# A change to a kernel

A Trainium2 kernel in raw Bass. Each change is traced through the code before it is run; then its result is given, and at the end why.

## The inputs

From the reference program:

~~~python
kernel_name = 'mk_cond_seq_d2_seqx_r2_1e7950'
~~~

The reference program's inputs, by name, type and shape:

~~~text
x: float32 [32, 128, 512]
cond_2048: float32 [32, 1024]
mask_BxS_ff1: float32 [32, 128]
mask_BxSx1_fk1: float32 [32, 128, 1]
L0_cond_norm_w: float32 [512]
L0_cond_norm_b: float32 [512]
L0_cond_q_w: float32 [512, 512]
L0_cond_q_b: float32 [512]
L0_cond_k_w: float32 [512, 512]
L0_cond_k_b: float32 [512]
L0_cond_v_w: float32 [512, 512]
L0_cond_v_b: float32 [512]
L0_cond_emb_w: float32 [1024, 1024]
L0_cond_emb_b: float32 [1024]
L0_cond_sb_norm_w: float32 [512]
L0_cond_sb_norm_b: float32 [512]
L0_cond_out_w: float32 [512, 512]
L0_cond_out_b: float32 [512]
L1_cond_ln_w: float32 [512]
L1_cond_ln_b: float32 [512]
L1_cond_Wq: float32 [512, 512]
L1_cond_bq: float32 [512]
L1_cond_Wk: float32 [512, 512]
L1_cond_bk: float32 [512]
L1_cond_Wv: float32 [512, 512]
L1_cond_bv: float32 [512]
L1_cond_W_emb: float32 [1024, 1024]
L1_cond_b_emb: float32 [1024]
L1_cond_ln2_w: float32 [512]
L1_cond_ln2_b: float32 [512]
L1_cond_W_out: float32 [512, 512]
L1_cond_b_out: float32 [512]
~~~

## The kernel

This version passes the check below. Parts that the changes do not touch are left out, as marked.

~~~python
from contextlib import ExitStack
import concourse.bass as bass
from concourse import mybir
F32 = mybir.dt.float32
F32R = mybir.dt.float32r
ALU = mybir.AluOpType
ACT = mybir.ActivationFunctionType
AX = mybir.AxisListType
P = 128
GROUP = 2
EPS = 1e-5
MASKED = -1000000.0
# ... lines 13 to 31 left out
def build(nc, t, out):
    B, T, D = t["x"].shape
    TE = t["cond_2048"].shape[1]
    C = D // P
    KE = TE // P
    N = GROUP * P
    G = B // GROUP
    assert T == P and B % (2 * GROUP) == 0 and 4 * B == P
    layers = [
        dict(H=16, nw=t["L0_cond_norm_w"], nb=t["L0_cond_norm_b"],
# ... lines 42 to 45 left out
        dict(H=8, nw=t["L1_cond_ln_w"], nb=t["L1_cond_ln_b"],
# ... lines 47 to 51 left out
    H0, H1 = layers[0]["H"], layers[1]["H"]
    DH0, DH1 = D // H0, D // H1
    HC0 = P // DH0
    WQ, WK, WV, WO = range(4)
    mask_bias = [nc.dram_tensor(f"mask_bias{l}", [B, P], F32, kind="Internal").ap() for l in range(2)]
    middle = nc.dram_tensor("between_layers", [B, T, D], F32, kind="Internal").ap()
    with ExitStack() as ctx:
# ... lines 59 to 69 left out
        place = [{j: j for j in range(4)}, {WK: WQ, WV: WK, WQ: WV, WO: WO}]
# ... lines 71 to 111 left out
        raw = [{j: [halves[1 + j][:, i] for i in range(2)] for j in (WQ, WK, WV)},
               {j: [halves[r][:, i] for i in range(2)] for j, r in ((WK, 1), (WV, 2), (WQ, 1), (WO, 3))}]
        raw[0][WO] = [q_t[:, 1, :].rearrange("p (c n) -> p c n", c=C // 2), v_s[:, 1]]
        cond_rows = v_s[0:B, 0].rearrange("p a b -> p (a b)")
        tanh_rows = z_s[0:B].rearrange("p a n -> p (a n)")
        silu_rows = yn[0:B].rearrange("p a n -> p (a n)")
        mask_rows = [z_a[0:B, l * P:(l + 1) * P] for l in range(2)]
        mask_tmp = [z_a[0:B, 2 * P:4 * P], th[0:B, 0:2 * P]]
        emb_rooms = room[:, 1:3, :].rearrange("p r (k n) -> p (r k) n", k=2)
        emb_prob = prob[:].rearrange("p a h n -> p (a h n)").rearrange("p (k n) -> p k n", k=4)
        emb_w = [[emb_prob[:, k] for k in range(4)] + [emb_rooms[:, k] for k in range(4)],
                 [emb_rooms[:, k % 4] for k in range(KE)]]
# ... lines 124 to 136 stand in the diff
        k_tok = [per_seq[:, b, :] for b in range(GROUP)]
        q_feat = [per_seq[:, GROUP + b, :] for b in range(GROUP)]
        kv_blocks = [per_seq[:, 2 * GROUP + b, :] for b in range(GROUP)]
        k_max = sb("k_max", [P, 2, 2 * GROUP])
        k_sum = sb("k_sum", [P, 2, 2, 2 * GROUP])
        k_rec = sb("k_rec", [P, 2, 2, 2 * GROUP])
        q_max = sb("q_max", [P, H1])
        q_sum = sb("q_sum", [P, H1])
        q_rec = sb("q_rec", [P, 2, GROUP, H1])
        rec0 = sb("rec0", [P, 2, H0])
        once = sem("once")
# ... lines 148 to 150 left out
        mask_in, mask_cut, mask_saved, mask_pe, mask_ready = (
# ... lines 152 to 161 left out
        TURN = {(0, WQ): 1, (0, WK): 2, (0, WV): 3, (1, WK): 4, (1, WV): 5, (1, WQ): 6}
# ... lines 163 to 169 left out
        s = stages("stats aggr rstd_a rstd_b neg_mean xn_full xn_turned xt_high xt_low "
                   "ka_pe kb_pe ka_out kb_out v_pe v_add v_mask mask_now qk_pe pv "
                   "y_norm stats2 aggr2 rstd2_a rstd2_b neg_mean2 yn_full h_pe z_a_full z_full tanh_full s_full "
                   "s_high s_low o_pe o_out res_full y_pe")
# ... lines 174 to 213 left out
        def _(sp):
# ... lines 215 to 245 left out
            def load_mask(f, b):
                sp.wait_ge(mask_saved, 16)
                sp.wait_ge(*done(s["masked3"], f + (b - 2)))
                at = f + b
                row = mask_bias[0][at.const:at.const + 1, :] if at.reg is None else mask_bias[0][bass.ds(at.value(), 1), :]
                sp.dma_start(mask_row[:, b, :], row.broadcast_to([P, P])).then_inc(s["mask_row_in"][b].sem, 16)
# ... lines 252 to 258 left out
            def load_back(l, k, b):
                sp.wait_ge(*landed(s["stored"], k + (-GROUP), b))
                sp.dma_start(x_res[:, b, :], sequence(src[l], k + (b - B * l))).then_inc(s["res_in"][b].sem, 16)
            def store(l, at, b, buf=x_out):
                sp.wait_ge(*done(s["o_out"], at))
                sp.dma_start(sequence(dst[l], at + (-B * l)), buf[:, b, :]).then_inc(s["stored"][b].sem, 16)
            def start():
                load_front(0, pair(0))
                load_norm(0)
                load_weight(0, WQ)
                load_weight(0, WK)
                load_wide(0, WV, VALUE_BIAS[0])
                load_col(0, QB, WQ, par_in[0])
# ... lines 272 to 277 left out
                load_wide(0, WO, OUT_BIAS[0])
# ... lines 279 to 281 left out
                load_weight(0, WO)
                load_emb(0, range(4))
                for j in (WQ, WK):
# ... lines 285 to 288 left out
                sp.dma_start(mask_bias[0], mask_tmp[0][:, P:2 * P]).then_inc(mask_saved, 16)
                for b in range(GROUP):
                    load_mask(pair(0), b)
                load_norm(1)
                for i, name in ((W2, "w2"), (B2, "b2"), (KB, WK)):
                    load_col(1, i, name, par_in[1])
                load_wide(1, WQ, QUERY_BIAS)
                load_wide(1, WV, VALUE_BIAS[1])
                load_wide(1, WO, OUT_BIAS[1])
                sp.wait_ge(mask_cut, 4)
                sp.dma_start(mask_bias[1], mask_tmp[1][:, P:2 * P]).then_inc(mask_saved, 16)
                sp.wait_ge(bias_sum_pe, 3)
# ... lines 301 to 322 stand in the diff
                    load_weight(1, WV)
                if i == G - 2:
                    sp.wait_ge(mask_saved, 32)
                    load_mask_pair(n)
                    sp.wait_ge(bias_pe, TURN[1, WK])
                    sp.wait_ge(w_split[1][WK], 1)
# ... lines 329 to 351 stand in the diff
                    store(1, k + (b - GROUP), b)
                    load_back(1, k, b)
                for at, buf in ((k, x_out), (f, x_in)):
                    for b in range(GROUP):
                        store(1, at + b, b, buf)
            start()
            steps(sp, step0, (0,))
            loop(sp, step0, *LOOPS[0])
            steps(sp, step0, (G - 3, G - 2))
            steps(sp, step_mixed, (G - 1,))
            steps(sp, step1, (G, G + 1))
# ... lines 363 to 369 left out
        def _(pool):
# ... lines 371 to 392 left out
            def norm1(n, b):
                pool.wait_ge(*landed(s["x_in_full"], n, b))
                rsqrt_norm(b, 0, "aggr", "rstd_a", "rstd_b", "neg_mean", "xn_full",
                           x_in[:, b, :], xn[:, b, :], n + b, "xn_turned")
# ... lines 397 to 409 left out
            def add_shift(k, b):
                pool.wait_ge(*done(s["z_a_full"], k + b))
                pool.wait_ge(*done(s["s_full"], k + (b - 2)))
                pool.tensor_tensor(chunks(z_s[:, b, :]), chunks(z_a[:]), film_of(0, 1, k + b), ALU.add
                                   ).then_inc(s["z_full"].sem, 1)
            def residual(l, k, b, buf=x_res):
                if buf is x_res:
                    pool.wait_ge(*landed(s["res_in"], k, b))
                else:
                    pool.wait_ge(*done(s["xn_full"], k + b))
                    pool.wait_ge(*done(s["stats"], k + b))
                pool.tensor_tensor(buf[:, b, :], buf[:, b, :], wide[:, OUT_BIAS[l], :], ALU.add
                                   ).then_inc(s["res_full"].sem, 1)
            def start():
                for b in range(GROUP):
                    norm1(pair(0), b)
                for b in range(GROUP):
                    norm1(pair(1), b)
                pool.wait_ge(mask_ready, 1)
# ... lines 429 to 453 stand in the diff
                residual(1, k, 0)
                norm1(n, 1)
                norm2(k, 0)
                v_mask(f, slot, 0)
                norm2(k, 1)
                residual(1, k, 1)
                v_mask(f, slot, 1)
            def drain(k, f):
                residual(1, k, 0)
                norm2(k, 0)
                v_mask(f, 1, 0)
                norm2(k, 1)
                residual(1, k, 1)
                v_mask(f, 1, 1)
                residual(1, f, 0, x_in)
                residual(1, f, 1, x_in)
# ... lines 470 to 480 left out
        def _(act):
            act.wait_ge(consts, 1)
            def high_part(l, j, some=range(C)):
                act.wait_ge(w_in[l][j], 32)
                act.wait_ge(norm_in[l], 16 * 2)
                if l == 1:
                    act.wait_ge(*done(s[{WK: "pb_pe", WV: "kb_pe", WQ: "v_pe", WO: "o_pe"}[j]], LAST0))
                for c in some:
                    a = raw[l][j][c // 2][:, c % 2]
                    if j == WO:
# ... lines 491 to 500 left out
            def xt_high(n, slot, b):
                act.wait_ge(*done(s["xn_turned"], n + b))
                act.activation(xt_hi[:, slot, :, b * P:(b + 1) * P], chunks(bank[FIRST["X"][b]][:]), ACT.Copy
                               ).then_inc(s["xt_high"].sem, 1)
            def q_out(f, slot, pair):
                act.wait_ge(*done(s["pa_pe" if pair == 0 else "pb_pe"], f))
                act.wait_ge(*done(s["qk_pe"], f + (-GROUP - 1)))
                from_bank = bank[FIRST["Q"][pair]][:].rearrange("p (c n) -> p c n", c=2)
# ... lines 509 to 513 left out
            def k_out(f, slot, pair):
                act.wait_ge(*done(s["ka_pe" if pair == 0 else "kb_pe"], f))
                act.wait_ge(*done(s["qk_pe"], f + (-GROUP - 1)))
                from_bank = bank[FIRST["K"][pair]][:].rearrange("p (c n) -> p c n", c=2)
# ... lines 518 to 522 left out
            def exps(k, b, some):
                act.wait_ge(*done(s["rec"], k + (b - 2)))
                for g in some:
                    act.wait_ge(*done(s[f"neg{g}"], k + b))
                    for c in range(C):
                        i, h = C * g + c, HC0 * c + g
                        last = act.activation(prob[:, b, i, :], prob[:, b, i, :], ACT.Exp, bias=neg_max[:, b, i:i + 1],
                                              accum_out=row_sum[:, b, h:h + 1])
                    last.then_inc(s[f"exp{g}"].sem, 1)
            def prob_turned(k, b, some):
                act.wait_ge(*done(s["pv"], k + (b - 1)))
                for g in some:
                    act.wait_ge(*done(s[f"pt_pe{g}"], k + b))
                    act.activation(prob_t[:, g, :], bank[FIRST["PT"][g % 2]][:], ACT.Copy).then_inc(s[f"pt_out{g}"].sem, 1)
            def y_t_out(k, b):
                act.wait_ge(*done(s["pv"], k + b))
                act.wait_ge(*done(s["y_pe"], k + (b - 1)))
                act.activation(y_t[:], bank[FIRST["PV"][b]][:], ACT.Copy).then_inc(s["pv_out"].sem, 1)
            def film1(k, b, bk=SECOND):
# ... lines 542 to 544 left out
                for c in range(C):
                    scale, shift = (film_ab[:, 1, i, c, at.const:at.const + 1] if at.reg is None
                                    else film_ab[:, 1, i, c, bass.ds(at.value(), 1)] for i in range(2))
                    last = act.activation(z_s[:, b, c * P:(c + 1) * P], bank[bk["H"][b]][:, c * P:(c + 1) * P],
                                          ACT.Identity, bias=shift, scale=scale)
                last.then_inc(s["z_full"].sem, 1)
            def tanh(k, b):
                act.wait_ge(*done(s["z_full"], k + b))
                act.wait_ge(*done(s["s_low"], k + (b - 1)))
                act.wait_ge(*done(s["s_high"], k + (b - 1)))
                act.activation(th[:], z_s[:, b, :], ACT.Tanh, scale=0.5).then_inc(s["tanh_full"].sem, 1)
            def s_high(k, b):
                act.wait_ge(*done(s["s_full"], k + b))
                act.wait_ge(*done(s["o_pe"], k + (b - 2)))
                act.activation(s_hi[:, b, :], s_s[:], ACT.Copy).then_inc(s["s_high"].sem, 1)
# ... lines 560 to 579 left out
            def start():
                f = pair(0)
                high_part(0, WQ, (0, 1))
                xt_high(f, 0, 0)
                high_part(0, WQ, (2, 3))
                xt_high(f, 0, 1)
                bias_part_out(0, WQ, 2)
                high_part(0, WK)
                act.wait_ge(bias_dve, 1)
                q_out(f, 0, 0)
                bias_part_out(0, WK, 3)
                high_part(0, WV)
                act.wait_ge(cond_in, 16)
                act.activation(tanh_rows, cond_rows, ACT.Tanh, scale=0.5).then_inc(cond_act, 1)
                q_out(f, 0, 1)
                bias_part_out(0, WV, 2)
                high_part(0, WO)
                act.wait_ge(bias_dve, 2)
                k_out(f, 0, 0)
                k_out(f, 0, 1)
# ... lines 600 to 610 stand in the diff
                q_out(f, slot, 0)
                prob_turned(k, 0, (0,))
# ... lines 613 to 618 stand in the diff
                prob_turned(k, 0, (3,))
                exps(k, 1, (1,))
                if i == G - 3:
                    bias_part_out(1, WK, 6)
                y_t_out(k, 0)
                k_out(f, slot, 0)
                prob_turned(k, 1, (0,))
                exps(k, 1, (2,))
                prob_turned(k, 1, (1,))
                exps(k, 1, (3,))
                k_out(f, slot, 1)
                if i == G - 2:
                    bias_part_out(1, WV, 6)
                    high_part(1, WK, (0, 1))
                prob_turned(k, 1, (2, 3))
# ... lines 634 to 656 stand in the diff
                exps(k, 1, (1,))
                bias_part_out(1, WQ, 1)
                y_t_out(k, 0)
                prob_turned(k, 1, (0,))
                exps(k, 1, (2,))
                prob_turned(k, 1, (1,))
                exps(k, 1, (3,))
# ... lines 664 to 672 stand in the diff
                q_exps(f, slot, 0)
                q_exps(f, slot, 1)
            def step1(i, n, f, k, late, slot):
                kt_out(k, 0)
                if i == G:
                    tanh(late + (-1), 1)
                qt_out(k, 0)
                kt_out(k, 1)
                if i != G:
                    q_exps(k, 1 - slot, 1)
                s_high(late + (-1), 1)
# ... lines 684 to 686 left out
                if i == G:
                    high_part(1, WO)
                    act.wait_ge(film_dve, 6)
                film1(k, 0)
                tanh(k, 0)
                q_exps(f, slot, 0)
                s_high(k, 0)
                film1(k, 1)
                xt_high(n, 1 - slot, 0)
                xt_high(n, 1 - slot, 1)
                tanh(k, 1)
            def drain(k, f):
# ... lines 699 to 702 left out
                s_high(k + (-GROUP), 1)
# ... lines 704 to 708 left out
                tanh(k, 0)
                kt_out(f, 0, DRAIN)
                kt_out(f, 1, DRAIN)
                s_high(k, 0)
                film1(k, 1)
                qt_out(f, 0, DRAIN)
                tanh(k, 1)
                q_exps(f, 1, 1)
                qt_out(f, 1, DRAIN)
                s_high(k, 1)
                for b in range(GROUP):
                    film1(f, b, DRAIN)
                    tanh(f, b)
                    s_high(f, b)
# ... lines 723 to 731 left out
        def _(dve):
# ... lines 733 to 743 left out
            def low_part(l, j, some=range(C)):
                for c in some:
                    dve.wait_ge(w_high[l][j], c + 1)
                    last = dve.scalar_tensor_tensor(out=lo[l][j][:, c], in0=raw[l][j][c // 2][:, c % 2],
                                                    scalar=0.5 if j == WO else col[:, l, NW, c:c + 1],
                                                    in1=hi[l][j][:, c].bitcast(F32), op0=ALU.mult, op1=ALU.subtract)
                if C - 1 in some:
                    last.then_inc(w_split[l][j], 1)
# ... lines 752 to 759 left out
            def embed_sum(l, part, b):
# ... lines 761 to 773 left out
            def film(l, b):
                per_col = lambda i: col[:, l, i, :].rearrange("p (c o) -> p c o", o=1).broadcast_to([P, C, B])
                scale, shift = (bank[b][:, i * C * B:(i + 1) * C * B].rearrange("p (c b) -> p c b", b=B) for i in range(2))
                dve.wait_ge(film_pe, l + 1)
                dve.wait_ge(par_in[l], PARS[l])
                for i, p in enumerate((W2, B2)):
                    dve.scalar_tensor_tensor(out=film_ab[:, l, i], in0=scale, scalar=1.0, in1=per_col(p),
                                             op0=ALU.add, op1=ALU.mult).then_inc(film_dve, 1)
                dve.wait_ge(film_dve, 3 * l + 2)
                dve.tensor_tensor(film_ab[:, l, 1], film_ab[:, l, 1], shift, ALU.add).then_inc(film_dve, 1)
# ... lines 784 to 790 left out
            def stats1(n, b):
                dve.wait_ge(*landed(s["x_in_full"], n, b))
                moments(0, b, x_in[:, b, :], "stats", "aggr", n + b)
            def xt_low(n, slot, b):
                dve.wait_ge(*done(s["xt_high"], n + b))
                hs = xt_hi[:, slot, :, b * P:(b + 1) * P]
                dve.tensor_tensor(xt_lo[:, slot, :, b * P:(b + 1) * P], chunks(bank[FIRST["X"][b]][:]), hs.bitcast(F32),
                                  ALU.subtract).then_inc(s["xt_low"].sem, 1)
            def softmax(k, b, some):
                if 0 in some:
                    dve.wait_ge(*landed(s["mask_row_in"], k, b))
                row = mask_row[:, b, :].rearrange("p (o n) -> p o n", o=1).broadcast_to([P, HC0, P])
                for c in some:
                    heads = slice(HC0 * c, HC0 * (c + 1))
                    dve.wait_ge(*done(s["qk_pe"], k + b))
                    dve.wait_ge(*done(s[f"pt_pe{c}"], k + (b - 2)))
                    dve.tensor_tensor(prob[:, b, heads, :], bank[c][:].rearrange("p (r n) -> p r n", r=HC0), row,
                                      ALU.add).then_inc(s[f"masked{c}"].sem, 1)
                    dve.wait_ge(*done(s[f"masked{c}"], k + b))
                    dve.tensor_reduce(neg_max[:, b, heads], prob[:, b, heads, :], AX.X, ALU.max, negate=True
                                      ).then_inc(s[f"neg{c}"].sem, 1)
# ... lines 812 to 815 left out
            def v_add(l, bk, f, slot, b):
                dve.wait_ge(*done(s["v_pe"], f + b))
                dve.wait_ge(*done(s["pv"], f + (b - 2 * GROUP)))
                dve.tensor_tensor(v_s[:, slot, b, :], bank[bk["V"][b]][:], wide[:, VALUE_BIAS[l], :], ALU.add
                                  ).then_inc(s["v_add"].sem, 1)
            def y_norm(l, k, kslot, b, bk=SECOND):
# ... lines 822 to 824 left out
                if l == 0:
                    dve.wait_ge(*done(s["rec"], k + b))
                    yb, h, rc = bank[FIRST["Y"][b]], H0, rec0[:, b, :]
                else:
                    dve.wait_ge(*done(s["qrec"], k + b))
                    yb, h, rc = bank[bk["Y"][b]], H1, q_rec[:, kslot, b, :]
                hv = lambda ap: ap.rearrange("p (h e) -> p h e", h=h)
                dve.tensor_tensor(hv(y_s[:]), hv(yb[:]),
                                  rc.rearrange("p (h o) -> p h o", o=1).broadcast_to([P, h, D // h]),
                                  ALU.mult).then_inc(s["y_norm"].sem, 1)
                dve.wait_ge(*done(s["y_norm"], k + b))
                moments(1, b, y_s[:], "stats2", "aggr2", k + b)
            def film_scale(k, b):
                dve.wait_ge(*done(s["h_pe"], k + b))
                dve.wait_ge(*done(s["z_full"], k + (b - 1)))
                dve.tensor_tensor(chunks(z_a[:]), chunks(bank[FIRST["H"][b]][:]), film_of(0, 0, k + b),
                                  ALU.mult).then_inc(s["z_a_full"].sem, 1)
            def silu(k, b):
                dve.wait_ge(*done(s["tanh_full"], k + b))
                dve.wait_ge(*done(s["s_high"], k + (b - 1)))
                dve.wait_ge(*done(s["s_low"], k + (b - 1)))
                dve.scalar_tensor_tensor(out=s_s[:], in0=th[:], scalar=1.0, in1=z_s[:, b, :],
                                         op0=ALU.add, op1=ALU.mult).then_inc(s["s_full"].sem, 1)
            def s_low_part(k, b):
                dve.wait_ge(*done(s["s_high"], k + b))
                dve.wait_ge(*done(s["o_pe"], k + (b - 2)))
                dve.tensor_tensor(s_lo[:, b, :], s_s[:], s_hi[:, b, :].bitcast(F32), ALU.subtract
                                  ).then_inc(s["s_low"].sem, 1)
            def output(bk, at, b, buf=x_res):
                dve.wait_ge(*done(s["o_pe"], at + b))
                dve.wait_ge(*done(s["res_full"], at + b))
                dve.tensor_tensor(buf[:, b, :], bank[bk["O"][b]][:], buf[:, b, :], ALU.add
                                  ).then_inc(s["o_out"].sem, 1)
            def k_soft(f, slot, pair):
# ... lines 859 to 863 left out
                from_bank = bank[SECOND["K"][pair]][:].rearrange("p (c n) -> p c n", c=2)
# ... lines 865 to 872 left out
                dve.tensor_reduce(k_max[:, pair, :], k_exp[:, slot, pair * D:(pair + 1) * D].rearrange("p (g n) -> p g n", n=P),
                                  AX.X, ALU.max, negate=True).then_inc(s[f"kmax{pair}"].sem, GROUP)
# ... lines 875 to 880 left out
            def q_add(bk, f, b):
                dve.wait_ge(*done(s["q_pe"], f + b))
                dve.wait_ge(*done(s["qsub"], f + (b - 1)))
                dve.tensor_tensor(q_tmp[:], bank[bk["Q"][b]][:], wide[:, QUERY_BIAS, :], ALU.add).then_inc(s["q_add"].sem, 1)
            def q_soft(f, slot, b):
                dve.wait_ge(*done(s["q_add"], f + b))
                qv = q_tmp[:].rearrange("p (h e) -> p h e", h=H1)
                dve.tensor_reduce(q_max[:], qv, AX.X, ALU.max).then_inc(s["qmax"].sem, 1)
# ... lines 889 to 894 left out
            def q_sums(f, slot, b):
                dve.wait_ge(*done(s["qexp"], f + b))
                dve.wait_ge(*done(s["qrec"], f + (b - 1)))
                dve.tensor_reduce(q_sum[:], q_exp[:, slot, b, :].rearrange("p (h e) -> p h e", h=H1), AX.X, ALU.add
                                  ).then_inc(s["qsum"].sem, 1)
                dve.wait_ge(*done(s["qsum"], f + b))
                dve.wait_ge(*done(s["y_norm"], f + (b - 2 * GROUP)))
# ... lines 902 to 912 left out
            def start():
                f = pair(0)
                for b in range(GROUP):
                    stats1(f, b)
                spread_norm_b(0)
                low_part(0, WQ, (0, 1))
                xt_low(f, 0, 0)
                low_part(0, WQ, (2, 3))
                xt_low(f, 0, 1)
                low_part(0, WK)
                bias_col(0, WQ, QB, 5)
                cut_mask(0)
                low_part(0, WV)
                for b in range(GROUP):
                    stats1(pair(1), b)
# ... lines 928 to 932 left out
                dve.tensor_copy(mask_col[:], bank[4][:, 0:2 * B]).then_inc(mask_ready, 1)
                low_part(0, WO)
                dve.wait_ge(cond_pe, 1)
                dve.tensor_scalar(silu_cond.rearrange("p k b -> p (k b)"), bank[2][:, 0:KE * B], 0.5, None, ALU.mult
                                  ).then_inc(cond_dve, 1)
                bias_wide(0, WV, VALUE_BIAS[0], 5)
                dve.wait_ge(bias_dve, TURN[0, WV])
                v_add(0, FIRST, f, 0, 0)
                cut_mask(1)
                v_add(0, FIRST, f, 0, 1)
                for b in range(GROUP):
# ... lines 944 to 972 stand in the diff
                    embed_sum(1, 1, 6)
# ... lines 974 to 1037 stand in the diff
                else:
                    output(SECOND, late + (-1), 0)
                q_sums(k, 1 - slot, 0)
                q_sums(k, 1 - slot, 1)
                kv_out(k, 1 - slot, 0)
                k_soft(f, slot, 0)
                stats1(n, 0)
                output(LAST_OUT if i == G else SECOND, late + (-1), 1)
                stats1(n, 1)
                k_soft(f, slot, 1)
                y_norm(1, k, 1 - slot, 0)
                kv_out(k, 1 - slot, 1)
                v_add(1, SECOND, f, slot, 0)
                y_norm(1, k, 1 - slot, 1)
                k_inverse(f, slot)
                if i == G:
                    low_part(1, WO)
                q_add(SECOND, f, 0)
                q_soft(f, slot, 0)
                silu(k, 0)
                v_add(1, SECOND, f, slot, 1)
                s_low_part(k, 0)
                q_add(SECOND, f, 1)
                xt_low(n, 1 - slot, 0)
                xt_low(n, 1 - slot, 1)
                q_soft(f, slot, 1)
                silu(k, 1)
                s_low_part(k, 1)
            def drain(k, f):
                output(LATE, k + (-GROUP), 0)
# ... lines 1068 to 1072 left out
                y_norm(1, k, 0, 0)
                kv_out(k, 0, 1)
                v_add(1, DRAIN, f, 1, 0)
                y_norm(1, k, 0, 1)
# ... lines 1077 to 1079 left out
                output(LATE, k + (-GROUP), 1)
                q_sums(f, 1, 0)
                v_add(1, DRAIN, f, 1, 1)
                silu(k, 0)
                s_low_part(k, 0)
# ... lines 1085 to 1088 left out
                y_norm(1, f, 1, 0, DRAIN)
                silu(k, 1)
                s_low_part(k, 1)
                q_sums(f, 1, 1)
                y_norm(1, f, 1, 1, DRAIN)
                output(LATER, k, 0)
                silu(f, 0)
                s_low_part(f, 0)
                output(LATER, k, 1)
                silu(f, 1)
                s_low_part(f, 1)
                output(DRAIN, f, 0, x_in)
                output(DRAIN, f, 1, x_in)
# ... lines 1102 to 1110 left out
        def _(pe):
            pe.wait_ge(consts, 1)
            before = {}
            def claim(b, *those):
                for sm, at in before.get(b, ()):
                    pe.wait_ge(*done(sm, at))
                before[b] = those
            def recount(reg, shift):
                for b, those in before.items():
                    before[b] = tuple((sm, At(reg, at.const + shift)) for sm, at in those)
            def times(signal, n):
                return Stage(signal), At(None, n - 1)
            def need(l, j):
                pe.wait_ge(w_split[l][j], 1)
            def bias_part(l, j, b):
                claim(b, times(bias_act, TURN[l, j]))
                pe.wait_ge(spread, l + 1)
                pe.wait_ge(w_in[l][j], 32)
                for c in range(C):
                    last = pe.matmul(bank[b][32 * c:32 * (c + 1), :], norm_b_32[:, c, :], raw[l][j][c // 2][:, c % 2],
                                     start=True, stop=True, tile_position=(0, 32 * c))
                last.then_inc(bias_pe, 1)
            def bias_sum(l, j, b, as_column):
                n = TURN[l, j]
                claim(b, times(bias_dve, n))
# ... lines 1136 to 1144 left out
            def embed(l, some, b, sums):
                claim(b, times(emb_dve, sums))
# ... lines 1147 to 1155 left out
            def film(l, b):
                claim(b, times(film_dve, 3 * (l + 1)))
                pe.wait_ge(emb_dve, EMB_SUMS[2 * l])
                for k in range(2 * C):
                    last = pe.matmul(bank[b][:, k * B:(k + 1) * B], emb_sum[l][:, (k % C) * P:(k % C + 1) * P],
                                     pick[:, (k // C) * B:(k // C + 1) * B], start=True, stop=True)
                last.then_inc(film_pe, 1)
            def turn(n, b):
                claim(FIRST["X"][b], (s["xt_low"], n + b))
                pe.wait_ge(*done(s["xn_full"], n + b))
                for c in range(C):
                    last = pe.transpose(bank[FIRST["X"][b]][:, c * P:(c + 1) * P], xn[:, b, c * P:(c + 1) * P], ident[:])
# ... lines 1168 to 1172 left out
            def project(l, f, slot, w, pair, to, sm, reader):
                claim(to, (s[reader], f))
                pe.wait_ge(*done(s["xt_low"], f + (GROUP - 1)))
# ... lines 1176 to 1182 left out
            def project_rows(l, f, slot, b, w, to, sm, reader):
                claim(to, (s[reader], f + b))
# ... lines 1185 to 1188 left out
            def queries0(f, slot, pair):
                project(0, f, slot, WQ, pair, FIRST["Q"][pair], ("pa_pe", "pb_pe")[pair], ("pa_out", "pb_out")[pair])
            def keys(l, f, slot, pair):
                project(l, f, slot, WK, pair, (FIRST, SECOND)[l]["K"][pair], ("ka_pe", "kb_pe")[pair],
                        ("ka_out", "kb_out")[pair])
            def values(l, bk, f, slot, b):
                project_rows(l, f, slot, b, WV, bk["V"][b], "v_pe", "v_add")
            def queries1(bk, f, slot, b):
                project_rows(1, f, slot, b, WQ, bk["Q"][b], "q_pe", "q_add")
            def scores(k, kslot, b):
# ... lines 1199 to 1203 left out
                for g in range(HC0):
                    claim(g, (s[f"masked{g}"], k + b))
# ... lines 1206 to 1212 left out
            def turn_probs(k, b, some):
                for g in some:
                    to = FIRST["PT"][g % 2]
                    pe.wait_ge(*done(s[f"exp{g}"], k + b))
                    claim(to, (s[f"pt_out{g}"], k + b))
                    for c in range(C):
                        last = pe.transpose(bank[to][:, c * P:(c + 1) * P], prob[:, b, C * g + c, :], ident[:])
                    last.then_inc(s[f"pt_pe{g}"].sem, 1)
            def weigh(k, kslot, b):
                to = FIRST["PV"][b]
                claim(to, (s["pv_out"], k + b))
                pe.wait_ge(*done(s["v_mask"], k + b))
                for g in range(HC0):
                    pe.wait_ge(*done(s[f"pt_out{g}"], k + b))
                for c in range(C):
                    for g in range(HC0):
                        h = HC0 * c + g
                        last = pe.matmul(bank[to][DH0 * g:DH0 * (g + 1), c * P:(c + 1) * P],
                                         v_s[:, kslot, b, h * DH0:(h + 1) * DH0], prob_t[:, g, c * P:(c + 1) * P],
                                         start=True, stop=True, tile_position=(0, DH0 * g))
                last.then_inc(s["pv"].sem, 1)
            def y_rows(k, b):
                to = FIRST["Y"][b]
                claim(to, (s["y_norm"], k + b))
# ... lines 1237 to 1240 left out
            def turn_yn(l, k, b, bk=SECOND):
                to = (FIRST, bk)[l]["H"][b]
                claim(to, (s["z_full" if l else "z_a_full"], k + b))
                pe.wait_ge(*done(s["yn_full"], k + b))
                for c in range(C):
                    last = pe.transpose(bank[to][:, c * P:(c + 1) * P], yn[:, b, c * P:(c + 1) * P], ident[:])
                last.then_inc(s["h_pe"].sem, 1)
            def output(l, bk, at, b):
                to = bk["O"][b]
                claim(to, (s["o_out"], at + b))
                pe.wait_ge(*done(s["s_low"], at + b))
                for kc in range(C):
                    last = three(bank[to][:], s_hi[:, b, kc * P:(kc + 1) * P], s_lo[:, b, kc * P:(kc + 1) * P],
                                 hi[l][WO][:, kc, :], lo[l][WO][:, kc, :], kc == 0, kc == C - 1)
                last.then_inc(s["o_pe"].sem, 1)
            def turn_k(k, kslot, b, bk=SECOND):
                to = bk["KT"][b]
                claim(to, (s["kt_out"], k + b))
# ... lines 1259 to 1264 left out
            def turn_q(k, kslot, b, bk=SECOND):
                to = bk["QT"][b]
                claim(to, (s["qt_out"], k + b))
# ... lines 1268 to 1271 left out
            def keys_values(k, kslot, b, bk=SECOND):
                to = bk["KV"][b]
                claim(to, (s["att_out"], k + b))
# ... lines 1275 to 1283 left out
            def query(k, b, bk=SECOND):
                to = bk["Y"][b]
                claim(to, (s["y_norm"], k + b))
# ... lines 1287 to 1292 left out
            def start():
# ... lines 1294 to 1296 left out
                bias_part(0, WQ, 2)
                need(0, WQ)
                queries0(f, 0, 0)
                bias_sum(0, WQ, 5, True)
                bias_part(0, WK, 3)
                queries0(f, 0, 1)
                claim(4, times(mask_ready, 1))
# ... lines 1304 to 1307 left out
                bias_part(0, WV, 2)
                need(0, WK)
# ... lines 1310 to 1312 left out
                claim(2, times(cond_dve, 2))
                pe.wait_ge(cond_dve, 1)
                for k in range(KE):
                    last = pe.transpose(bank[2][:, k * B:(k + 1) * B], silu_rows[:, k * P:(k + 1) * P], ident[0:B, 0:B])
                last.then_inc(cond_pe, 1)
                need(0, WV)
                values(0, FIRST, f, 0, 0)
                bias_sum(0, WV, 5, False)
                values(0, FIRST, f, 0, 1)
                for b in range(GROUP):
                    turn(pair(1), b)
                embed(0, range(KE), 5, EMB_SUMS[0])
# ... lines 1325 to 1337 stand in the diff
                keys(0, f, slot, 0)
                if i == G - 3:
                    bias_part(1, WK, 6)
                weigh(k, 1 - slot, 0)
                turn_probs(k, 1, (0, 1))
# ... lines 1343 to 1357 stand in the diff
                turn(n, 1)
# ... lines 1359 to 1406 stand in the diff
                keys_values(k, 1 - slot, 0)
                if i == G:
                    output(0, LAST_OUT, late + (-1), 1)
                else:
                    output(1, SECOND, late + (-1), 1)
                keys(1, f, slot, 1)
                query(k, 0)
                keys_values(k, 1 - slot, 1)
                values(1, SECOND, f, slot, 0)
                query(k, 1)
                queries1(SECOND, f, slot, 0)
                turn_yn(1, k, 0)
                values(1, SECOND, f, slot, 1)
                queries1(SECOND, f, slot, 1)
                turn_yn(1, k, 1)
                turn(n, 0)
                turn(n, 1)
            def drain(k, f):
# ... lines 1425 to 1427 left out
                output(1, LATE, k + (-GROUP), 0)
# ... lines 1429 to 1437 left out
                output(1, LATE, k + (-GROUP), 1)
                values(1, DRAIN, f, 1, 1)
                turn_yn(1, k, 0)
# ... lines 1441 to 1443 left out
                turn_yn(1, k, 1)
# ... lines 1445 to 1450 left out
                output(1, LATER, k, 0)
                turn_yn(1, f, 0, DRAIN)
                output(1, LATER, k, 1)
                turn_yn(1, f, 1, DRAIN)
                output(1, DRAIN, f, 0)
                output(1, DRAIN, f, 1)
# ... lines 1457 to 1480 left out
~~~

## The check

Each version is built for the chip and then run in the instruction-level simulator with its race detector on. The run must end, and the outputs must be finite and agree with the reference within bounds. A version can fail by a data race, a semaphore race, a deadlock, NaN or inf, wrong values, a read of memory that it has not written, or a refusal by the build. The simulator fills memory that was never written with NaN and refuses most reads of bytes that still belong to an earlier tile. The race detector takes semaphore waits and drains, with what follows from them, as order. Queue order serves between TensorE's matmuls and transposes, except in the row-tile case below; on another engine it does not order a compute instruction's write after an earlier compute instruction's read, whatever the distance. It also counts as data races, when nothing orders them, two engines on one PSUM bank and 32-partition quadrant, reads included; two matmuls from different row tiles of one tiling mode into one bank and quadrant; and two Pool instructions in which different Q7 cores both read or both write the same 16 partitions, the cores being counted from each operand's start partition. A wait on an engine's compute instruction covers its earlier compute instructions. Most reads of SBUF or PSUM bytes last written under another tensor's name are refused, padding included.

## Change 1, to the kernel above

~~~diff
--- before.py
+++ after.py
@@ -124,13 +124,13 @@
         emb_bias = [y_s, spare]
         emb_sum = [yn[:, 0, :], spare[:]]
         bank = [ctx.enter_context(nc.psum_tensor(f"bank{i}", [P, D], F32)) for i in range(8)]
-        FIRST = dict(X=(0, 1), PT=(4, 5), Q=(6, 7), K=(0, 1), V=(3, 4), PV=(7, 7), Y=(2, 2), H=(6, 7), O=(5, 6))
+        FIRST = dict(X=(0, 1), PT=(4, 5), Q=(6, 7), K=(0, 1), V=(3, 4), PV=(7, 7), Y=(2, 2), H=(6, 5), O=(6, 7))
         SECOND = dict(X=(0, 1), K=(6, 7), V=(0, 6), Q=(2, 4), KT=(2, 4), QT=(3, 3), KV=(4, 4), Y=(5, 1), H=(3, 7), O=(5, 1))
         MIXED = FIRST | dict(K=(6, 7), V=(0, 1), Q=(3, 4))
         LATE = dict(O=(5, 3))
         LATER = dict(O=(6, 3))
         DRAIN = SECOND | dict(V=(0, 6), Q=(2, 2), KT=(4, 5), QT=(1, 0), KV=(4, 5), Y=(2, 1), H=(0, 4), O=(5, 7))
-        LAST_OUT = dict(O=(None, 1))
+        LAST_OUT = dict(O=(7, 1))
         k_exp = q_t
         q_exp = room[:, 0, :].rearrange("p (s b d) -> p s b d", s=2, b=GROUP)
         per_seq = prob[:].rearrange("p a h n -> p (a h n)").rearrange("p (j d) -> p j d", d=D)
@@ -301,22 +301,23 @@
                 load_emb_bias(1, eb1_in)
             def step0(i, n, f, k, late, slot):
                 load_front(1 if i == G - 2 else 0, n)
-                load_back(0, k, 0)
-                if i == 0:
+                if i == 0:
+                    load_back(0, k, 0)
                     load_back(0, k, 1)
                     sp.wait_ge(emb_pe, KE)
                     load_emb(1, range(4))
                 load_mask(f, 0)
                 if late:
+                    store(0, late + (-1), 0)
+                    load_back(0, k, 0)
+                load_mask(f, 1)
+                if late:
                     store(0, late, 1)
-                if i != 0:
                     load_back(0, k, 1)
-                load_mask(f, 1)
                 if i == 0:
                     for j in range(4):
                         sp.wait_ge(emb_pe, KE + j + 1)
                         load_emb(1, (4 + j,))
-                store(0, k, 0)
                 if i == 0:
                     sp.wait_ge(emb_pe, 2 * KE)
                     load_weight(1, WK)
@@ -329,23 +330,18 @@
                     load_weight(1, WQ)
             def step_mixed(i, n, f, k, late, slot):
                 load_front(1, n)
+                store(0, late + (-1), 0)
                 load_back(0, k, 0)
                 store(0, late, 1)
                 load_back(0, k, 1)
                 load_mask_pair(n)
                 sp.wait_ge(*done(s["pv"], LAST0))
                 load_weight(1, WO)
-                store(0, k, 0)
             def step1(i, n, f, k, late, slot):
                 load_front(1, n)
-                if i == G:
-                    load_back(1, k, 0)
-                    store(0, late, 1)
-                else:
-                    store(1, late + (-1), 0)
-                    load_back(1, k, 0)
-                    store(1, late, 1)
-                load_back(1, k, 1)
+                for b in range(GROUP):
+                    store(0 if i == G else 1, late + (b - 1), b)
+                    load_back(1, k, b)
                 load_mask_pair(n)
             def drain(k, f):
                 for b in range(GROUP):
@@ -429,25 +425,28 @@
                 for b in range(GROUP):
                     v_mask(pair(0), 0, b)
             def step0(i, n, f, k, late, slot):
+                if late:
+                    add_shift(late + (-1), 1)
                 norm1(n, 0)
+                norm1(n, 1)
                 if i == 0:
                     pool.wait_ge(par_in[0], PARS[0])
                 residual(0, k, 0)
-                norm1(n, 1)
                 norm2(k, 0)
-                residual(0, k, 1)
                 v_mask(f, slot, 0)
                 if i == 0:
                     pool.wait_ge(film_dve, 3)
                 add_shift(k, 0)
                 norm2(k, 1)
+                residual(0, k, 1)
                 v_mask(f, slot, 1)
                 if i == G - 1:
                     for g in range(2):
                         pool.wait_ge(*done(s[f"pt_pe{g}"], LAST0))
                     pool.memset(per_seq[:, 2 * GROUP:3 * GROUP, :], 0.0).then_inc(zeroed, 1)
-                add_shift(k, 1)
             def step1(i, n, f, k, late, slot):
+                if i == G:
+                    add_shift(late + (-1), 1)
                 norm1(n, 0)
                 if i == G:
                     pool.wait_ge(par_in[1], PARS[1])
@@ -600,11 +599,9 @@
                 for b in range(GROUP):
                     xt_high(pair(1), 1, b)
             def step0(i, n, f, k, late, slot):
+                exps(k, 0, (0,))
                 if late:
                     tanh(late + (-1), 1)
-                exps(k, 0, (0,))
-                if late:
-                    s_high(late + (-1), 1)
                 exps(k, 0, (1,))
                 if i == 0:
                     act.wait_ge(w_split[0][WO], 1)
@@ -613,6 +610,8 @@
                 exps(k, 0, (2,))
                 prob_turned(k, 0, (1,))
                 exps(k, 0, (3,))
+                if late:
+                    s_high(late + (-1), 1)
                 q_out(f, slot, 1)
                 prob_turned(k, 0, (2,))
                 exps(k, 1, (0,))
@@ -634,23 +633,23 @@
                 if i == G - 2:
                     high_part(1, WK, (2, 3))
                 y_t_out(k, 1)
+                xt_high(n, 1 - slot, 0)
+                xt_high(n, 1 - slot, 1)
                 if i == 0:
                     act.wait_ge(mask_saved, 32)
                 tanh(k, 0)
-                xt_high(n, 1 - slot, 0)
-                xt_high(n, 1 - slot, 1)
                 s_high(k, 0)
                 if i == G - 2:
                     high_part(1, WV)
             def step_mixed(i, n, f, k, late, slot):
+                exps(k, 0, (0,))
                 tanh(late + (-1), 1)
-                exps(k, 0, (0,))
-                s_high(late + (-1), 1)
                 exps(k, 0, (1,))
                 prob_turned(k, 0, (0,))
                 exps(k, 0, (2,))
                 prob_turned(k, 0, (1,))
                 exps(k, 0, (3,))
+                s_high(late + (-1), 1)
                 prob_turned(k, 0, (2,))
                 exps(k, 1, (0,))
                 prob_turned(k, 0, (3,))
@@ -664,9 +663,9 @@
                 prob_turned(k, 1, (2, 3))
                 high_part(1, WQ)
                 y_t_out(k, 1)
-                tanh(k, 0)
                 xt_high(n, 1 - slot, 0)
                 xt_high(n, 1 - slot, 1)
+                tanh(k, 0)
                 s_high(k, 0)
                 k_exps(f, slot, 0)
                 k_exps(f, slot, 1)
@@ -944,29 +943,31 @@
                     xt_low(pair(1), 1, b)
                 embed_sum(0, 0, 5)
             def step0(i, n, f, k, late, slot):
+                softmax(k, 0, (0, 1))
                 if late:
                     film_scale(late + (-1), 1)
+                if i == 0:
+                    film(0, 5)
+                softmax(k, 0, (2, 3))
+                if late:
+                    silu(late + (-1), 1)
+                stats1(n, 0)
+                softmax(k, 1, (0,))
+                if late:
+                    s_low_part(late + (-1), 1)
+                softmax(k, 1, (1, 2))
+                if late:
+                    output(FIRST, late + (-1), 0)
+                if i == 0:
+                    embed_sum(1, 0, 6)
                 if i == G - 3:
                     spread_norm_b(1)
-                softmax(k, 0, (0, 1))
-                if i == 0:
-                    film(0, 5)
-                if late:
-                    silu(late + (-1), 1)
-                softmax(k, 0, (2,))
-                if late:
-                    s_low_part(late + (-1), 1)
-                softmax(k, 0, (3,))
-                stats1(n, 0)
-                softmax(k, 1, (0, 1, 2))
-                if late:
-                    output(FIRST, late + (-1), 1)
-                if i == 0:
-                    embed_sum(1, 0, 6)
                 softmax(k, 1, (3,))
                 stats1(n, 1)
                 sums_inverse(k, 0)
                 y_norm(0, k, 1 - slot, 0)
+                if late:
+                    output(FIRST, late + (-1), 1)
                 sums_inverse(k, 1)
                 v_add(0, FIRST, f, slot, 0)
                 if i == 0:
@@ -974,64 +975,65 @@
                 if i == G - 3:
                     bias_col(1, WK, KB, 6)
                 if i == 0:
-                    dve.wait_ge(mask_saved, 16)
+                    dve.wait_ge(mask_saved, 32)
                     dve.wait_ge(film_dve, 3)
                 film_scale(k, 0)
                 if i == G - 2:
                     low_part(1, WK, (0, 1))
+                xt_low(n, 1 - slot, 0)
+                xt_low(n, 1 - slot, 1)
+                y_norm(0, k, 1 - slot, 1)
                 silu(k, 0)
                 if i == G - 2:
                     bias_wide(1, WV, VALUE_BIAS[1], 3)
-                y_norm(0, k, 1 - slot, 1)
                 s_low_part(k, 0)
-                xt_low(n, 1 - slot, 0)
-                xt_low(n, 1 - slot, 1)
                 v_add(0, FIRST, f, slot, 1)
                 if i == G - 2:
                     low_part(1, WK, (2, 3))
                     low_part(1, WV)
-                output(FIRST, k, 0)
                 if i == 0:
                     film(1, 6)
             def step_mixed(i, n, f, k, late, slot):
+                softmax(k, 0, (0, 1))
                 film_scale(late + (-1), 1)
-                softmax(k, 0, (0, 1))
+                softmax(k, 0, (2, 3))
                 silu(late + (-1), 1)
-                softmax(k, 0, (2,))
-                s_low_part(late + (-1), 1)
-                softmax(k, 0, (3,))
                 dve.wait_ge(bias_dve, TURN[1, WK])
                 k_soft(f, slot, 0)
                 stats1(n, 0)
-                softmax(k, 1, (0, 1, 2))
-                output(FIRST, late + (-1), 1)
+                softmax(k, 1, (0,))
+                s_low_part(late + (-1), 1)
+                softmax(k, 1, (1, 2))
+                output(FIRST, late + (-1), 0)
                 softmax(k, 1, (3,))
                 k_soft(f, slot, 1)
                 stats1(n, 1)
                 sums_inverse(k, 0)
                 y_norm(0, k, 1 - slot, 0)
+                output(FIRST, late + (-1), 1)
                 sums_inverse(k, 1)
                 dve.wait_ge(bias_dve, TURN[1, WV])
                 v_add(1, MIXED, f, slot, 0)
                 v_add(1, MIXED, f, slot, 1)
+                low_part(1, WQ, (0, 1))
                 film_scale(k, 0)
-                low_part(1, WQ)
-                silu(k, 0)
-                y_norm(0, k, 1 - slot, 1)
-                s_low_part(k, 0)
+                low_part(1, WQ, (2, 3))
                 xt_low(n, 1 - slot, 0)
                 xt_low(n, 1 - slot, 1)
+                y_norm(0, k, 1 - slot, 1)
                 bias_wide(1, WQ, QUERY_BIAS, 4)
+                silu(k, 0)
+                s_low_part(k, 0)
                 dve.wait_ge(bias_dve, TURN[1, WQ])
                 q_add(MIXED, f, 0)
                 q_soft(f, slot, 0)
-                output(FIRST, k, 0)
                 k_inverse(f, slot)
                 q_add(MIXED, f, 1)
                 q_soft(f, slot, 1)
             def step1(i, n, f, k, late, slot):
                 if i == G:
                     film_scale(late + (-1), 1)
+                    output(LAST_OUT, late + (-1), 0)
                     silu(late + (-1), 1)
                     s_low_part(late + (-1), 1)
                     dve.wait_ge(zeroed, 1)
@@ -1325,13 +1327,17 @@
             def step0(i, n, f, k, late, slot):
                 scores(k, 1 - slot, 0)
                 queries0(f, slot, 0)
+                if late:
+                    turn_yn(0, late + (-1), 1)
                 if i == 0:
                     film(0, 5)
                 queries0(f, slot, 1)
                 turn_probs(k, 0, (0, 1))
                 scores(k, 1 - slot, 1)
+                if i == 1:
+                    need(0, WO)
                 if late:
-                    output(0, FIRST, late + (-1), 1)
+                    output(0, FIRST, late + (-1), 0)
                 if i == 0:
                     embed(1, range(4), 6, EMB_SUMS[1])
                 turn_probs(k, 0, (2, 3))
@@ -1343,15 +1349,17 @@
                 y_rows(k, 0)
                 if i == G - 2:
                     bias_part(1, WV, 6)
+                if late:
+                    output(0, FIRST, late + (-1), 1)
                 keys(0, f, slot, 1)
+                turn_probs(k, 1, (2, 3))
                 values(0, FIRST, f, slot, 0)
                 if i == 0:
                     embed(1, range(4, KE), 6, EMB_SUMS[2])
                 if i == G - 3:
                     bias_sum(1, WK, 6, True)
-                turn_probs(k, 1, (2, 3))
+                weigh(k, 1 - slot, 1)
                 turn_yn(0, k, 0)
-                weigh(k, 1 - slot, 1)
                 if i == G - 2:
                     bias_sum(1, WV, 3, False)
                 turn(n, 0)
@@ -1359,48 +1367,46 @@
                 y_rows(k, 1)
                 values(0, FIRST, f, slot, 1)
                 if i == 0:
-                    need(0, WO)
-                output(0, FIRST, k, 0)
-                turn_yn(0, k, 1)
-                if i == 0:
-                    kept = before[6]
                     film(1, 6)
-                    claim(6, *kept)
             def step_mixed(i, n, f, k, late, slot):
                 scores(k, 1 - slot, 0)
                 need(1, WK)
                 keys(1, f, slot, 0)
+                turn_yn(0, late + (-1), 1)
                 keys(1, f, slot, 1)
                 turn_probs(k, 0, (0, 1))
                 scores(k, 1 - slot, 1)
-                output(0, FIRST, late + (-1), 1)
+                output(0, FIRST, late + (-1), 0)
                 turn_probs(k, 0, (2, 3))
                 need(1, WV)
                 values(1, MIXED, f, slot, 0)
-                bias_part(1, WQ, 1)
                 weigh(k, 1 - slot, 0)
                 turn_probs(k, 1, (0, 1))
                 y_rows(k, 0)
+                output(0, FIRST, late + (-1), 1)
+                bias_part(1, WQ, 1)
+                turn_probs(k, 1, (2, 3))
                 values(1, MIXED, f, slot, 1)
-                turn_probs(k, 1, (2, 3))
+                weigh(k, 1 - slot, 1)
                 turn_yn(0, k, 0)
-                weigh(k, 1 - slot, 1)
                 bias_sum(1, WQ, 4, False)
                 turn(n, 0)
                 turn(n, 1)
                 y_rows(k, 1)
                 need(1, WQ)
                 queries1(MIXED, f, slot, 0)
-                output(0, FIRST, k, 0)
-                turn_yn(0, k, 1)
                 queries1(MIXED, f, slot, 1)
             def step1(i, n, f, k, late, slot):
+                if i == G:
+                    turn_yn(0, late + (-1), 1)
                 turn_k(k, 1 - slot, 0)
                 turn_q(k, 1 - slot, 0)
                 turn_k(k, 1 - slot, 1)
                 if i == G + 1:
                     need(1, WO)
-                if i != G:
+                if i == G:
+                    output(0, LAST_OUT, late + (-1), 0)
+                else:
                     output(1, SECOND, late + (-1), 0)
                 keys(1, f, slot, 0)
                 turn_q(k, 1 - slot, 1)
~~~

### Trace

1. The diff, hunk by hunk.
 - Banks: FIRST H=(6,5), O=(6,7); LAST_OUT O=(7,1).
 - SP step0/step_mixed/step1: the store of `late + (-1)`, sequence 0, moves into the next step, with `load_back` of x_res behind it.
 - Pool: `add_shift(.,1)` moves to the next step's head; norm1 and residual are reordered.
 - ACT: tanh, s_high and xt_high are reordered.
 - DVE: film_scale, silu, s_low_part and output are reordered; `mask_saved` 16 becomes 32.
 - PE step0: `turn_yn(.,1)` and both outputs move to the next step; the `kept` lines around `film(1, 6)` go.
 - PE step_mixed: the same, and `bias_part(1, WQ, 1)` moves from before `weigh(k, 1 - slot, 0)` to after `y_rows(k, 0)` and `output(0, FIRST, late + (-1), 1)`.
 - PE step1 at i == G: the tail of the last layer-0 pair is added.

2. Sizes: `4 * B == P` gives B=32, G=16. The calls `steps(sp, step0, (0,))`, a loop, (13, 14), mixed 15, then 16 and 17 are printed for SP. The other engines' calls are left out.

3. SP and x_res. Does deferring the store leave x_res overwritten? `store(0, late + (-1), 0)` waits on `o_out`, and `load_back(0, k, 0)` waits on `landed(s["stored"], k + (-GROUP), b)`. With k=2, late-1 is 0, so sequence 0 is stored before sequence 2 is loaded. `residual(0, k, 0)` waits on `res_in`. DVE reaches `output(FIRST, late + (-1), 0)` without needing that residual, since its `res_full` came from the step before. This closes.

4. PE step0, middle trip, bank by bank.
 - Bank 6: queries0 pair 0, output(late-1,0) after `pa_out`, turn_yn(k,0) after `o_out`.
 - Bank 5: turn_yn(late-1,1), then turn_probs g=1 after `z_a_full`.
 - Bank 7: queries0 pair 1, weigh(k,0), output(late-1,1) after `pv_out`, weigh(k,1) after `o_out`.
 
 Can ACT stall this? q_out for pair 0 precedes `prob_turned(k, 0, (0,))`, and `y_t_out(k, 0)` needs only weigh(k,0) and earlier work. `s_high(late + (-1), 1)` now sits after `exps(k, 0, (3,))`; its silu input is on DVE before `stats1(n, 0)`. No cycle shows in a middle trip.

5. Pool in step0. `norm1(n, 1)` now precedes `residual(0, k, 0)`. It needs moments from `stats1(n, 1)`, which DVE reaches after `softmax(k, 1, (3,))`. Before that point DVE needs `tanh_full` of late-1, hence the `add_shift(late + (-1), 1)` that now heads Pool's step. Satisfied.

6. Step i=13: PE `bias_part(1, WK, 6)` is issued before `weigh(k, 1 - slot, 0)`. ACT has `bias_part_out(1, WK, 6)` before `y_t_out(k, 0)`. PE's bias matmuls depend on the bank 6 reader, `output(FIRST, late + (-1), 0)`, which DVE issues before `softmax(k, 1, (3,))`. ACT's bias copy is therefore fed before anything on PE needs `pv_out(k,0)`.

7. Step i=0: `film(1, 6)` now leaves `before[6]` holding `times(film_dve, 6)`, that is At(None, 5). The removed lines put the `z_a_full` claim back. `recount` turns every held entry into `At(reg, at.const + shift)`. If the loop entry calls it, bank 6's first claim waits on film_dve with a count that grows with the register, while film_dve ends at 6 (three increments for each of two layers). The caller lies in left-out lines, so this stays a strong suspicion of a hang, not a certainty.

8. step_mixed, i=15, PE order around the moved line:
 `weigh(k, 1 - slot, 0)`, `turn_probs(k, 1, (0, 1))`, `y_rows(k, 0)`, `output(0, FIRST, late + (-1), 1)`, `bias_part(1, WQ, 1)`.
 
 ACT's order around `bias_part_out(1, WQ, 1)` in the same step is unchanged:
 `exps(k, 1, (1,))`, `bias_part_out(1, WQ, 1)`, `y_t_out(k, 0)`.
 
 Can PE reach bias_part without y_t_out? The weigh runs `claim(to, (s["pv_out"], k + b))` with `to = FIRST["PV"][0]` = 7, so bank 7 then holds the entry (pv_out, k). The added output uses `bk["O"][1]`, also 7. Its `claim(to, (s["o_out"], at + b))` first runs `pe.wait_ge(*done(sm, at))` for that held entry. PE therefore waits until pv_out covers k.

9. Who signals pv_out for k? Only `y_t_out(k, 0)`: `ACT.Copy).then_inc(s["pv_out"].sem, 1)`. On ACT it stands behind `bias_part_out(1, WQ, 1)`. The body of bias_part_out is left out, but it evacuates the bias partials that `bias_part` writes to bank 1, for which the printed signal is `last.then_inc(bias_pe, 1)`. Without a wait on that it would read bank 1 before the product exists. The Trainium skill's architecture page says each engine has its own instruction stream and that engines synchronize only through semaphores; its PSUM page says ScalarE's queue is strict FIFO. A held bias_part_out therefore holds y_t_out.

10. Could the bias_pe count already be met by another product? `TURN` gives WK 4, WV 5, WQ 6 in layer 1. bias_part increments bias_pe once for each projection, and `bias_part(1, WQ, 1)` is the last. SP's visible wait, `bias_pe, TURN[1, WK]`, counts it in the same way. No earlier increment can stand for the sixth. The cycle is: PE output waits for pv_out(k); ACT y_t_out(k) waits behind bias_part_out; bias_part_out waits for the sixth bias_pe; that matmul stands behind the PE output. `y_rows(k, 0)`, reading the y_t that y_t_out writes, closes the same cycle one line earlier. Before the change, bias_part stood ahead of the weigh, so the cycle did not exist.

11. Remaining places, briefly. In step1 at i == G, output(late-1,0) goes to bank 7 and DVE reads `LAST_OUT` bank 7; film_scale reads FIRST H[1], bank 5, where turn_yn(late-1,1) writes. The banks agree. DVE's `mask_saved` 32 is met by SP's second save in start(), which needs `mask_cut` 4 from DVE's start.

12. Forecast: the cycle in step_mixed is independent of timing and stops PE and ACT at i=15, with step 7's loop claim possibly stopping PE earlier. Both are hangs. No unordered access was found ahead of them, so the run is expected never to finish.

Verdict before the run: it deadlocks (chance of passing: 3 in 100).

### Result

The version deadlocked.

~~~text
DeadlockException: Deadlock detected!
simulate(): machine quiescent with 5 timeline(s) still parked — deadlock:
  The program has branches, so an instruction said to be still to come may never run.
  Core 0: PE is stuck at I-5161 (EventSemaphore, just before kernel.py:1172): film_dve (Sem131) is 6 and must be >= 10. Everything found on this core that adds to it has run; DVE I-3059 (TensorTensor, kernel.py:782) is the last in program order.
  Core 0: SP is stuck at I-8077 (FusedRegOps, just before kernel.py:251): masked3 (Sem206) is 6 and must be >= 7. DVE I-3098 (TensorTensor, kernel.py:806) adds 1 on each pass of its loop, and DVE is stuck in that loop at I-3085; 9 more instructions would add to it.
  Core 0: PL is stuck at I-681 (RegisterAlu, just before kernel.py:409): z_a_full (Sem189) is 5 and must be >= 6. DVE I-3086 (TensorTensor, kernel.py:839) adds 1 on each pass of its loop, and DVE is stuck in that loop at I-3085; 10 more instructions would add to it.
  Core 0: DVE is stuck at I-3085 (EventSemaphore, just before kernel.py:839): h_pe (Sem188) is 5 and must be >= 6. PE I-5191 (Matmult, kernel.py:1248) adds 1 on each pass of its loop, and PE is stuck in that loop at I-5161; 22 more instructions would add to it.
  Core 0: ACT is stuck at I-1662 (EventSemaphore, just before kernel.py:554): z_full (Sem190) is 5 and must be >= 6. PL I-683 (TensorTensor, kernel.py:409) adds 1 on each pass of its loop, and PL is stuck in that loop at I-681; 22 more instructions would add to it.
~~~

## Trying a fix

Step 7 found it: PE waits for film_dve 10 while the count rests at 6, since recount moved bank 6's film claim with the loop. The claim before film(1, 6) must return. Steps 8 to 10's bias_part cycle remains behind it; that moved line goes back before weigh.

~~~diff
--- before.py
+++ after.py
@@ -1368,5 +1368,7 @@
                 values(0, FIRST, f, slot, 1)
                 if i == 0:
+                    kept = before[6]
                     film(1, 6)
+                    claim(6, *kept)
             def step_mixed(i, n, f, k, late, slot):
                 scores(k, 1 - slot, 0)
@@ -1381,9 +1383,9 @@
                 need(1, WV)
                 values(1, MIXED, f, slot, 0)
+                bias_part(1, WQ, 1)
                 weigh(k, 1 - slot, 0)
                 turn_probs(k, 1, (0, 1))
                 y_rows(k, 0)
                 output(0, FIRST, late + (-1), 1)
-                bias_part(1, WQ, 1)
                 turn_probs(k, 1, (2, 3))
                 values(1, MIXED, f, slot, 1)
~~~

PE waits for film_dve 6 once, before the loop, and bank 6 enters it with the z_a_full claim that each later step also leaves. In step_mixed the sixth bias_pe again precedes every wait on pv_out of k. DVE reaches film(1, 6) without needing later PE work. The remaining risk is a race or a wait in the reordered steps, some of whose helpers are left out, that the early hang hid. Chance of passing: 80 in 100.

The patched version passed the check.

The run confirms that neither hang remains and that the check finds no race; the patched version was not run on a chip. The patch cures the fault. It takes back two edits of the change, and PE again waits for film_dve at the end of i = 0. Issuing `film(1, 6)` before `turn_yn(0, k, 0)` on PE, and earlier on DVE to match, would likely make that extra claim needless. Moving `bias_part_out(1, WQ, 1)` behind `y_t_out(k, 0)` on ACT would likely break the second cycle too. No run tested the `bias_part` hunks alone.

The forecast's "each later step also leaves" is too wide: step1 ends bank 6 with `values(1, SECOND, f, slot, 1)`, whose claim is v_add. The caller of `recount` is left out, but a wait for film_dve 10 on a claim written as 6 shows that it shifted the claim.

## Why change 1 failed

The deciding rule is in the code: `recount` rewrites every held claim as `At(reg, at.const + shift)`, so a one-time total held at loop entry becomes a count that grows with the trips. Before the change `claim(6, *kept)` waited for film_dve and put `z_a_full` back, a stage that does grow with the loop.

The message fits this. One turn_yn at i = 0 and two each at i = 1 and 2 make the 5 of h_pe, so PE stands at i = 3, likely at bank 6's claim in `queries0(f, slot, 0)`. Likely a loop pass holds two steps, four sequences, which takes the wait from 6 to 10.

The rule of the second, unrun fault: a product that ACT must read ahead of `y_t_out(k, 0)` has to precede PE's first wait on pv_out of k. `bias_part` ahead of the weigh gave that.

A chip would hang too, on what the Trainium skill's hang guide calls an unsatisfiable semaphore wait.

The trace in hindsight. The forecast was right that the version hangs. It rests on a wrong first cause: steps 8 to 10 lead with the step_mixed cycle, while the run stopped on the claim of step 7.

Step 12 is false in "stops PE and ACT at i=15": both stopped in the loop, PE at i = 3. Its "possibly stopping PE earlier" was certain. Step 4 listed bank 6 for a middle trip without the held film entry. Step 1 is false in "both outputs move to the next step": before the change `output(0, FIRST, late + (-1), 1)` already stood in the next step, in step0 and step_mixed alike, so only the output of sequence 0 moves there, and that of sequence 1 moves later within the step.

Step 7 named the cause and the total of 6, but left it open because the caller of `recount` is left out; the result settles it.

The step_mixed cycle was never reached by a run. It is likely real, resting on the unseen body of `bias_part_out`.

To carry over. When a change moves or drops a one-time product on a bank before a loop, or the claim put back behind it, check which claim that bank still holds at loop entry, and whether `recount` turns its fixed total into one that grows past the last increment.
